# A change to a kernel

A Trainium2 kernel in Tile for eight cores. Each change is traced through the code before it is run; then its result is given, and at the end why.

## The inputs

From the reference program:

~~~python
kernel_name = 'mk_adj_resnorm_d2_adj_r2_ae2b60'
_drawn_inputs = setup_float32
def setup_float32(seed: int=0):
    np.random.seed(seed)
    _w = jnp.asarray
    def _rec_inputs():
        import jax
        import jax.numpy as jnp
        _gk = jax.random.key(0)
        x = -0.000929 + 1 * jax.random.normal(jax.random.fold_in(_gk, 1), (4096, 128), jnp.float32)
        _a = jax.random.bernoulli(jax.random.fold_in(_gk, 2), 0.00390625, (4096, 4096))
        _a = jnp.logical_or(_a, jnp.eye(4096, dtype=bool))
        _af = _a.astype(jnp.float32)
        _af = _af * jax.random.uniform(jax.random.fold_in(_gk, 3), (4096, 4096), jnp.float32, 0.05, 1)
        adj = _af
        return (x, adj)
    x, adj = _rec_inputs()
    def _L0_gnn_setup():
        import jax, jax.numpy as jnp
        import numpy as np
        N = 4096
        H = 128
        key = jax.random.key(0)
        k_x, k_A, k_W = jax.random.split(key, 3)
        x = jax.random.normal(k_x, (N, H), dtype=jnp.float32)
        A = jax.random.uniform(k_A, (N, N), dtype=jnp.float32)
        alpha = jnp.array([0.5], dtype=jnp.float32)
        bound = 1.0 / np.sqrt(H)
        W = jax.random.uniform(k_W, (H, H), dtype=jnp.float32, minval=-bound, maxval=bound)
        b = jnp.zeros((H,), dtype=jnp.float32)
        t = jnp.zeros((1,), dtype=jnp.float32)
        return {'t': t, 'x': x, 'A': A, 'alpha': alpha, 'W': W, 'b': b}
    _L0_gnn_all = _L0_gnn_setup()
    _L0_gnn_in = {k: v for k, v in _L0_gnn_all.items() if k in ('t', 'alpha', 'W', 'b')}
    del _L0_gnn_all
    def _L1_gnn_setup():
        import jax, jax.numpy as jnp
        import numpy as np
        K = 5
        TAU = 0.5
        N = 4096
        IN_DIM = 128
        OUT_DIM = 128
        def _cheb_coeff(k_order: int, tau: float) -> jnp.ndarray:
            ks = jnp.arange(k_order, dtype=jnp.float32)
            x_k = jnp.cos(jnp.pi * (ks + 0.5) / k_order)
            return 2.0 / k_order * jnp.exp(-tau * x_k)
        key = jax.random.key(0)
        k1, k2, k3 = jax.random.split(key, 3)
        x = jax.random.normal(k1, (N, IN_DIM), dtype=jnp.float32)
        laplacian = jax.random.normal(k2, (N, N), dtype=jnp.float32) / np.sqrt(N)
        limit = np.sqrt(6.0 / (IN_DIM + OUT_DIM))
        theta = jax.random.uniform(k3, (K, IN_DIM, OUT_DIM), dtype=jnp.float32, minval=-limit, maxval=limit)
        return {'x': x, 'laplacian': laplacian, 'theta': theta}
    _L1_gnn_all = _L1_gnn_setup()
    _L1_gnn_in = {k: v for k, v in _L1_gnn_all.items() if k in ('theta',)}
    del _L1_gnn_all
    return {'x': x, 'adj': adj, 'L0_gnn_t': _L0_gnn_in['t'], 'L0_gnn_alpha': _L0_gnn_in['alpha'], 'L0_gnn_W': _L0_gnn_in['W'], 'L0_gnn_b': _L0_gnn_in['b'], 'L1_gnn_theta': _L1_gnn_in['theta']}
def setup_float32(seed=0):
    import zlib
    import numpy as np
    out = dict(_drawn_inputs(seed))
    spreads = {'L0_gnn_b': (0.0, 0.1)}
    factors = {}
    for name, (base, spread) in spreads.items():
        noise = np.random.default_rng([zlib.crc32(name.encode()), seed]).standard_normal(out[name].shape)
        drawn = base * np.exp(spread * noise) if base else spread * noise
        out[name] = jnp.asarray(drawn.astype(out[name].dtype))
    for name, factor in factors.items():
        out[name] = (out[name] * factor).astype(out[name].dtype)
    return out
def setup_inputs():
    return {k: jnp.asarray(v).astype(jnp.bfloat16) for k, v in setup_float32(0).items()}
~~~

## The kernel

This version passes the check below.

~~~python
import math
from concourse import bass
from concourse import mybir
NC = 8
P = 128
D = 128
N = 4096
RPC = N // NC
IB = RPC // P
NCH = N // P
K = 5
TAU = 0.5
EPS = 1e-5
BF = mybir.dt.bfloat16
F32 = mybir.dt.float32
ALU = mybir.AluOpType
ACT = mybir.ActivationFunctionType
ENG = mybir.EngineType
def input_shard_spec():
    rows = (("core_a", "core_b", "hbm"), None)
    return {"adj": rows}
def _coeffs():
    return [2.0 / K * math.exp(-TAU * math.cos(math.pi * (k + 0.5) / K)) for k in range(K)]
def kernel(tc, ins, outs):
    nc = tc.nc
    x, adj = ins["x"], ins["adj"]
    W, bvec, alpha, theta = ins["L0_gnn_W"], ins["L0_gnn_b"], ins["L0_gnn_alpha"], ins["L1_gnn_theta"]
    out = outs[0]
    ck = _coeffs()
    LCH = 16
    with (
        tc.sbuf_pool(name="big", bufs=1) as big,
        tc.sbuf_pool(name="sm", bufs=1) as sm,
        tc.sbuf_pool(name="wk", bufs=4) as wk,
        tc.psum_pool(name="tps", bufs=4) as tps,
        tc.psum_pool(name="aps", bufs=1) as aps,
        tc.manual_schedule(engines={ENG.PE, ENG.DVE, ENG.Activation, ENG.Pool}),
    ):
        NR = NC // 2
        A = [[big.tile([P, 2 * RPC], BF, name=f"A{i}_{R}") for R in range(NR)] for i in range(IB)]
        AT = [[big.tile([P, 2, IB, P], BF, name=f"AT{i}_{R}") for R in range(NR)] for i in range(IB)]
        XS = [big.tile([P, 2, 2, 256], BF, name=f"XS{R}") for R in range(NR)]
        WX = D + 2
        xall = [big.tile([P, 2, IB, WX], BF, name=f"xall{R}") for R in range(NR)]
        x_sb = sm.tile([P, IB, D], BF, name="x_sb")
        w_sb = sm.tile([P, D], BF, name="w_sb")
        b_sb = sm.tile([P, D], BF, name="b_sb")
        a_sb = sm.tile([P, 1], BF, name="a_sb")
        th4_sb = sm.tile([P, D], BF, name="th4_sb")
        th_sb = sm.tile([P, K - 1, D], BF, name="th_sb")
        adj_v = adj[:, :].rearrange("(h p q) n -> h q p n", h=2, q=2)
        ident = sm.tile([P, P], BF, name="ident")
        warm = sm.tile([P, 512], BF, name="warm")
        eps_t = sm.tile([P, 1], F32, name="eps_t")
        sq = sm.tile([P, 1], F32, name="sq")
        nc.gpsimd.memset(ident[:], 0.0)
        nc.gpsimd.affine_select(
            out=ident[:], in_=ident[:], compare_op=ALU.not_equal, fill=1.0, base=0, pattern=[[-1, P]], channel_multiplier=1
        )
        nc.vector.memset(warm[:], 0.0)
        nc.vector.memset(eps_t[:], EPS)
        for R in range(NR):
            nc.vector.memset(xall[R][:, :, :, D:], 1.0)
        nc.scalar.dma_start(out=w_sb[:], in_=W[:, :])
        nc.scalar.dma_start(out=a_sb[:], in_=alpha[:].partition_broadcast(P))
        nc.scalar.activation(out=sq[:], in_=eps_t[:], func=ACT.Sqrt, bias=eps_t[:, 0:1])
        pid = nc.gpsimd.partition_id()
        nc.gpsimd.dma_start(
            out=x_sb[:].rearrange("p (h q) d -> p h (q d)", h=2),
            in_=x[bass.ds(pid * RPC, RPC), :].rearrange("(h p q) d -> p h (q d)", h=2, q=2),
        )
        def load_a(i, R, c0=0, c1=2 * RPC):
            nc.sync.dma_start(out=A[i][R][:, c0:c1], in_=adj_v[i // 2, i % 2, :, R * 2 * RPC + c0 : R * 2 * RPC + c1])
        def load_x(R):
            nc.sync.dma_start(
                out=XS[R][:],
                in_=x[R * 2 * RPC : (R + 1) * 2 * RPC, :].rearrange("(r h p q) d -> p r h (q d)", r=2, h=2, q=2),
            )
        load_a(0, 0, 0, RPC)
        load_a(0, 0, RPC, 2 * RPC)
        load_x(0)
        load_a(1, 0)
        load_a(0, 1)
        load_x(1)
        load_a(1, 1)
        load_a(2, 0)
        load_a(0, 2)
        load_x(2)
        load_a(1, 2)
        load_a(0, 3)
        load_x(3)
        load_a(1, 3)
        nc.sync.dma_start(out=b_sb[:], in_=bvec[:].partition_broadcast(P))
        load_a(2, 1)
        nc.sync.dma_start(out=th4_sb[:], in_=theta[K - 1, :, :])
        for i, R in [(2, 2), (2, 3), (3, 0), (3, 1), (3, 2), (3, 3)]:
            load_a(i, R)
        nc.sync.dma_start(out=th_sb[:], in_=theta[: K - 1, :, :].rearrange("k d o -> d k o"))
        wps = tps.tile([P, 512], F32, name="tp", tag="tp")
        def filler(n):
            for _ in range(n):
                nc.tensor.matmul(out=wps[:], lhsT=warm[:, :P], rhs=warm[:], start=True, stop=True)
        filler(6)
        a_f = sm.tile([P, 1], F32, name="a_f")
        oma = sm.tile([P, 1], F32, name="oma")
        xo = sm.tile([P, IB, D], F32, name="xo")
        eall = [big.tile([P, IB, NC, D], BF, name=f"eall{s}") for s in range(4)]
        yall = [big.tile([P, NC, 2, D], BF, name=f"yall{h}") for h in range(2)]
        ths = sm.tile([P, K, D], BF, name="ths")
        wT = sm.tile([P, D], BF, name="wT")
        x1b = sm.tile([P, IB, D], BF, name="x1b")
        x1T = sm.tile([P, RPC], BF, name="x1T")
        e = [sm.tile([P, IB, D], BF, name=f"e{s}") for s in range(4)]
        yb = sm.tile([P, IB, D], BF, name="yb")
        out_v = out[:, :].rearrange("(r h p q) d -> h p r q d", r=NC, h=2, q=2)
        with tc.collective(
            replica_groups=[list(range(NC))],
            shared_outs=[t[:] for t in yall + eall],
            sems=16 + 4,
        ) as cc:
            sem = cc.sems
            acc = [aps.tile([P, 512], F32, name=f"acc{i}", tag=f"acc{i}") for i in range(IB)]
            def T(i, R, eng):
                tp = tps.tile([P, 2, IB, P], BF, name="tp", tag="tp")
                for rr in range(2):
                    for g in range(IB):
                        c0 = rr * RPC + (g // 2) * 256 + g % 2
                        nc.tensor.transpose(out=tp[:, rr, g, :], in_=A[i][R][:, c0 : c0 + 255 : 2], identity=ident[:])
                if eng == "v":
                    nc.vector.tensor_copy(out=AT[i][R][:], in_=tp[:])
                else:
                    nc.scalar.copy(out=AT[i][R][:], in_=tp[:])
            def put_x(R, eng):
                e_ = nc.vector if eng == "v" else nc.gpsimd
                e_.tensor_copy(out=xall[R][:, :, :, :D], in_=XS[R][:].rearrange("p r h (q d) -> p r (h q) d", q=2))
            def w_transpose():
                tp = tps.tile([P, 1024], BF, name="tp", tag="tp")
                nc.tensor.transpose(out=tp[:, :P], in_=w_sb[:], identity=ident[:])
                nc.scalar.copy(out=wT[:], in_=tp[:, :P])
            def m0(i, R):
                for rr in range(2):
                    for g in range(IB):
                        nc.tensor.matmul(
                            out=acc[i][:, :WX], lhsT=AT[i][R][:, rr, g, :], rhs=xall[R][:, rr, g, :],
                            start=(R == 0 and rr == 0 and g == 0), stop=(R == NR - 1 and rr == 1 and g == IB - 1),
                        )
            def ln_stats(z):
                st = wk.tile([P, 6], F32, name="st", tag="st")
                mv = wk.tile([P, 2], F32, name="mv", tag="mv")
                rs = wk.tile([P, 1], F32, name="rs", tag="rs")
                nc.vector.bn_stats(out=st[:], in_=z)
                nc.vector.bn_aggr(out=mv[:], in_=st[:])
                nc.scalar.activation(out=rs[:], in_=mv[:, 1:2], func=ACT.Sqrt, bias=eps_t[:, 0:1])
                return mv, rs
            def ln_apply(z, dst, mv, rs):
                nc.vector.reciprocal(out=rs[:], in_=rs[:])
                nc.vector.tensor_scalar(out=dst, in0=z, scalar1=mv[:, 0:1], scalar2=rs[:, 0:1], op0=ALU.subtract, op1=ALU.mult)
            t0 = {}
            def tail0_a(i):
                ab = wk.tile([P, D], BF, name="ab", tag="ab")
                dgt = wk.tile([P, 1], F32, name="dgt", tag="dgt")
                inv = wk.tile([P, 1], F32, name="inv", tag="inv")
                nc.vector.scalar_tensor_tensor(
                    out=ab[:], in0=acc[i][:, :D], scalar=a_f[:, 0:1], in1=xo[:, i, :], op0=ALU.mult, op1=ALU.add
                )
                dg = dgt[:]
                nc.vector.tensor_scalar(
                    out=dg, in0=acc[i][:, D : D + 1], scalar1=a_f[:, 0:1], scalar2=oma[:, 0:1], op0=ALU.mult, op1=ALU.add
                )
                nc.vector.scalar_tensor_tensor(out=inv[:], in0=dg, scalar=0.0, in1=dg, op0=ALU.is_equal, op1=ALU.add)
                nc.vector.reciprocal(out=inv[:], in_=inv[:])
                nc.vector.scalar_tensor_tensor(out=inv[:], in0=dg, scalar=0.0, in1=inv[:], op0=ALU.not_equal, op1=ALU.mult)
                t0[i] = [ab, inv]
            def tail0_t(i):
                tp = tps.tile([P, 1024], BF, name="tp", tag="tp")
                nc.tensor.transpose(out=tp[:, :P], in_=t0[i][0][:], identity=ident[:])
                abT = wk.tile([P, D], BF, name="abT", tag="abT")
                nc.scalar.copy(out=abT[:], in_=tp[:, :P])
                t0[i].append(abT)
            def tail0_w(i):
                ab, inv, abT = t0[i]
                ps = tps.tile([P, 512], F32, name="tp", tag="tp")
                nc.tensor.matmul(out=ps[:, :D], lhsT=abT[:], rhs=wT[:], start=True, stop=True)
                u = wk.tile([P, D], F32, name="u", tag="u")
                z = wk.tile([P, D], F32, name="z", tag="z")
                nc.vector.scalar_tensor_tensor(out=u[:], in0=ps[:, :D], scalar=inv[:, 0:1], in1=b_sb[:], op0=ALU.mult, op1=ALU.add)
                nc.vector.scalar_tensor_tensor(out=z[:], in0=u[:], scalar=0.0, in1=x_sb[:, i, :], op0=ALU.max, op1=ALU.add)
                t0[i] = (z, *ln_stats(z[:]))
            def tail0_n(i):
                z, mv, rs = t0[i]
                ln_apply(z[:], x1b[:, i, :], mv, rs)
            def tx(i):
                tp = tps.tile([P, 1024], BF, name="tp", tag="tp")
                nc.tensor.transpose(out=tp[:, :P], in_=x1b[:, i, :], identity=ident[:])
                nc.scalar.copy(out=x1T[:, i * P : (i + 1) * P], in_=tp[:, :P])
            def send(s, i):
                inc = cc.remote_dma_broadcast_einops(
                    eall[s][:, i, :, :], e[s][:, i, :], remote_sem=sem[s * 4 + i], repeat="R p f -> S p R f"
                )
                cc.wait_inc(sem[s * 4 + i], inc, acquire=[eall[s][:, i, :, :]])
            def e4(i):
                ps = tps.tile([P, 512], F32, name="tp", tag="tp")
                nc.tensor.matmul(out=ps[:, :D], lhsT=x1T[:, i * P : (i + 1) * P], rhs=ths[:, 4, :], start=True, stop=True)
                nc.scalar.copy(out=e[0][:, i, :], in_=ps[:, :D])
                send(0, i)
            stage_acc = {}
            tt = sm.tile([P, IB, D], F32, name="tt")
            def pre_final(i):
                nc.gpsimd.tensor_scalar(out=tt[:, i, :], in0=e[2][:, i, :], scalar1=-0.5, scalar2=None, op0=ALU.mult)
                nc.gpsimd.tensor_tensor(out=tt[:, i, :], in0=tt[:, i, :], in1=x1b[:, i, :], op=ALU.add)
            def acc_mm(s, i, lhsT, rhs, stop):
                start = (s, i) not in stage_acc
                if start:
                    stage_acc[s, i] = aps.tile([P, 512], F32, name=f"acc{i}", tag=f"acc{i}")
                nc.tensor.matmul(out=stage_acc[s, i][:, :D], lhsT=lhsT, rhs=rhs, start=start, stop=stop)
            def base(s, i):
                acc_mm(s, i, x1T[:, i * P : (i + 1) * P], ths[:, 3 - s, :], False)
            def unit(s, i, g, last=False):
                for r in range(NC):
                    acc_mm(s, i, AT[i][r // 2][:, r % 2, g, :], eall[s][:, g, r, :], last and r == NC - 1)
            def fin(s, i):
                a = stage_acc[s, i][:, :D]
                if s == 0:
                    nc.vector.tensor_scalar(out=e[1][:, i, :], in0=a, scalar1=2.0, scalar2=None, op0=ALU.mult)
                elif s == 1:
                    nc.vector.scalar_tensor_tensor(out=e[2][:, i, :], in0=a, scalar=2.0, in1=e[0][:, i, :], op0=ALU.mult, op1=ALU.subtract)
                elif s == 2:
                    nc.vector.scalar_tensor_tensor(out=e[3][:, i, :], in0=e[1][:, i, :], scalar=-0.5, in1=a, op0=ALU.mult, op1=ALU.add)
                if s < 3:
                    send(s + 1, i)
                    return
                z2 = wk.tile([P, D], F32, name="z2", tag="z2")
                nc.vector.tensor_tensor(out=z2[:], in0=tt[:, i, :], in1=a, op=ALU.add)
                ln_apply(z2[:], yb[:, i, :], *ln_stats(z2[:]))
                inc = cc.remote_dma_broadcast_einops(yall[i // 2][:, :, i % 2, :], yb[:, i, :], remote_sem=sem[16 + i], repeat="R p f -> S p R f")
                cc.wait_inc(sem[16 + i], inc, acquire=[yall[i // 2][:, :, i % 2, :]])
                if i % 2 == 1:
                    nc.sync.dma_start(out=out_v[i // 2], in_=yall[i // 2][:])
            def small():
                nc.vector.tensor_copy(out=a_f[:], in_=a_sb[:])
                nc.vector.tensor_scalar(out=oma[:], in0=a_sb[:], scalar1=-1.0, scalar2=1.0, op0=ALU.mult, op1=ALU.add)
            def own_x():
                nc.vector.tensor_scalar(out=xo[:], in0=x_sb[:], scalar1=oma[:, 0:1], scalar2=None, op0=ALU.mult)
            def theta4():
                nc.gpsimd.tensor_scalar(out=ths[:, 4, :], in0=th4_sb[:], scalar1=2.0 * ck[4], scalar2=None, op0=ALU.mult)
            def thetas():
                for k in range(4):
                    nc.gpsimd.tensor_scalar(out=ths[:, k, :], in0=th_sb[:, k, :], scalar1=ck[k], scalar2=None, op0=ALU.mult)
            named = {"small": small, "own": own_x, "th4": theta4, "th": thetas, "W": w_transpose}
            tails = {"a": tail0_a, "t": tail0_t, "w": tail0_w, "n": tail0_n, "x": tx, "e": e4}
            order = """
                T00v W X0v m00 T10s T01v m10 X1v small m01 T11s T20v m11 own T02s m20 X2p T12v m02 T03s m12 X3p T13v
                m03 a0 T21s m13 t0 T22v a1 m21 w0 T23s t1 m22 th4 n0 T30v w1 m23 a2 x0 T31s t2 n1 m30 e0
                T32v x1 w2 m31 e1 T33s m32 n2 u00 x2 m33 a3 e2 u10 t3 u20 u30 w3 u01 th u11 u21 n3 u31 x3 u02 e3 u12 u22 u32
            """
            for o in order.split():
                if o in named:
                    named[o]()
                elif o[0] == "T":
                    T(int(o[1]), int(o[2]), o[3])
                elif o[0] == "X":
                    put_x(int(o[1]), o[2])
                elif o[0] == "m":
                    m0(int(o[1]), int(o[2]))
                elif o[0] == "u":
                    unit(0, int(o[1]), int(o[2]))
                else:
                    tails[o[0]](int(o[1]))
            for i in range(4):
                base(0, i)
            for i in range(4):
                unit(0, i, 3, last=True)
                fin(0, i)
            for s in range(1, 4):
                if s < 3:
                    pre = [(0, 0), (1, 0), (0, 1), (1, 1), (0, 2), (1, 2), (2, 0), (2, 1)]
                    post = [(0, 3), (1, 3), (2, 2), (2, 3), (3, 0), (3, 1), (3, 2), (3, 3)]
                else:
                    pre = [(0, 0), (1, 0), (0, 1), (1, 1), (0, 2), (1, 2), (2, 0)]
                    post = [(0, 3), (1, 3), (2, 1), (2, 2), (2, 3), (3, 0), (3, 1), (3, 2), (3, 3)]
                for i, g in pre:
                    unit(s, i, g)
                for i in range(4):
                    base(s, i)
                if s == 3:
                    for i in range(4):
                        pre_final(i)
                for i, g in post:
                    unit(s, i, g, last=(g == 3))
                    if g == 3:
                        fin(s, i)
~~~

## The check

Each version is built for the chip and then run in the instruction-level simulator with its race detector on. The run must end, and the outputs must be finite and agree with the reference within bounds. A version can fail by a data race, a semaphore race, a deadlock, NaN or inf, wrong values, a read of memory that it has not written, or a refusal by the build. The simulator fills memory that was never written with NaN and refuses most reads of bytes that still belong to an earlier tile. Tile gives a tile its slot at its first write; tiles of one tag take their slots in the order in which the code first writes them, while other ready work may be reordered; a deadlock over slots is found when the kernel is built.

## Change 1, to the kernel above

~~~diff
--- before.py
+++ after.py
@@ -19,6 +19,128 @@
 def input_shard_spec():
     rows = (("core_a", "core_b", "hbm"), None)
     return {"adj": rows}
+NR = NC // 2
+LOADS = "A00a A00b X0 A10 A01 X1 A11 A20 A02 X2 A12 A03 X3 A13 b A21 t4 A22 A23 A30 A31 A32 A33 th".split()
+COST = {"A": 794, "X": 794, "b": 182, "t4": 182, "th": 728}
+def plan(loads=LOADS, first=9866, own_at=15000):
+    arrive, t, idx = {}, first, {}
+    for n, l in enumerate(loads):
+        c = COST.get(l) or COST[l[0]] / (2 if l[-1] in "ab" and len(l) == 4 else 1)
+        t += c
+        if n == 1:
+            t += 240
+        if t > own_at and "own" not in arrive:
+            t += 397
+            arrive["own"] = t + 1600
+        arrive[l.rstrip("ab") if len(l) == 4 else l] = t + 1270
+        idx[l[:3]] = n
+    steps = {}
+    def add(name, eng, dur, deps, prio, alloc=False, frees=None, at=0):
+        engs = dur if isinstance(dur, dict) else {eng: dur}
+        steps[name] = dict(engs=engs, deps=deps, prio=prio, alloc=alloc, frees=frees, at=at)
+    PE_V, V_PE, VV = 190, 170, 130
+    add(("small",), "v", 140, [], -50, at=13500)
+    add(("xd",), "p", 700, [], -30, at=own_at)
+    add(("own",), "v", 396, [(("small",), VV), (("xd",), 0)], -50, at=arrive["own"])
+    add(("W",), "t", 66, [], 3.5, alloc=True, at=12400)
+    add(("Wc",), "s", 158, [(("W",), PE_V)], -60, frees=("W",))
+    add(("th4",), "v", 100, [], -10, at=arrive["t4"])
+    for k in range(K - 1):
+        add(("th", k), "v", 100, [], 50 - k, at=arrive["th"])
+    for R in range(NR):
+        if R < 2:
+            add(("X", R), "v", 335, [], -40, at=arrive[f"X{R}"])
+        else:
+            add(("X", R), "p", 976, [], -40, at=arrive[f"X{R}"])
+    for i in range(IB):
+        for R in range(NR):
+            n = idx[f"A{i}{R}"]
+            add(("T", i, R), "t", 528, [], n - 1.5, alloc=True, at=arrive[f"A{i}{R}"])
+            add(("V", i, R), None, {"v": 598, "s": 904}, [(("T", i, R), PE_V)], n, frees=("T", i, R))
+            deps = [(("V", i, R), V_PE), (("X", R), V_PE)]
+            if R:
+                deps.append((("m", i, R - 1), 0))
+            add(("m", i, R), "t", 540, deps, max(n, idx[f"X{R}"]))
+        last = ("m", i, NR - 1)
+        c = -100 + i
+        add(("ab", i), "v", 263, [(last, PE_V), (("own",), VV)], c)
+        add(("dg", i), "v", 186, [(last, PE_V), (("small",), VV), (("ab", i), 0)], c)
+        add(("i1", i), "v", 70, [(("dg", i), VV)], c + 5)
+        add(("i2", i), "v", 75, [(("i1", i), VV)], c + 5)
+        add(("i3", i), "v", 70, [(("i2", i), VV)], c + 5)
+        add(("tt", i), "t", 66, [(("ab", i), V_PE)], c, alloc=True)
+        add(("tc", i), "s", 158, [(("tt", i), PE_V)], c, frees=("tt", i))
+        add(("w", i), "t", 66, [(("tc", i), V_PE), (("Wc",), V_PE)], c, alloc=True)
+        add(("u", i), "v", 263, [(("w", i), PE_V), (("i3", i), VV)], c, frees=("w", i))
+        add(("z", i), "v", 202, [(("u", i), VV)], c)
+        add(("bs", i), "v", 202, [(("z", i), VV)], c)
+        add(("ba", i), "v", 75, [(("bs", i), VV)], c)
+        add(("sq", i), "s", 188, [(("ba", i), VV)], c)
+        add(("rc", i), "v", 75, [(("sq", i), VV)], c)
+        add(("ap", i), "v", 256, [(("rc", i), VV)], c)
+        add(("x1", i), "t", 66, [(("ap", i), V_PE)], c, alloc=True)
+        add(("xc", i), "s", 158, [(("x1", i), PE_V)], c, frees=("x1", i))
+        add(("e4", i), "t", 66, [(("xc", i), V_PE), (("th4",), V_PE)], c, alloc=True)
+        add(("ec", i), "s", 158, [(("e4", i), PE_V)], c, frees=("e4", i))
+        add(("send", 0, i), "p", 150, [(("ec", i), 100)], c)
+    pre = [(0, 0), (1, 0), (0, 1), (1, 1), (0, 2), (1, 2), (2, 0), (2, 1)]
+    post = [(0, 3), (1, 3), (2, 2), (2, 3), (3, 0), (3, 1), (3, 2), (3, 3)]
+    for s in range(4):
+        for i in range(IB):
+            dep = [(("fin", s - 1, i), V_PE)] if s else [(("dg", i), V_PE)]
+            add(("base", s, i), "t", 66, dep + [(("xc", i), V_PE), (("th", 3 - s), V_PE)], 1000 + 100 * s + 10 + i / 10)
+            for g in range(IB):
+                o = (pre + post).index((i, g))
+                if s == 0:
+                    o = g * 4 + i
+                o += 10 if o >= 8 else 0
+                d = [(("send", s, g), 2250)] + ([(("V", i, R), V_PE) for R in range(NR)] if s == 0 else [])
+                for hf in range(2):
+                    add(("unit", s, i, g, hf), "t", 264, dep + d, 1000 + 100 * s + o)
+            parts = [(("unit", s, i, g, hf), PE_V) for g in range(IB) for hf in range(2)] + [(("base", s, i), PE_V)]
+            c = -200 + i
+            if s < 3:
+                add(("fin", s, i), "v", 263, parts, c)
+                add(("send", s + 1, i), "p", 150, [(("fin", s, i), 100)], c)
+            else:
+                add(("pf", i), "p", 900, [(("fin", 1, i), VV), (("ap", i), VV)], 100 + i, at=0)
+                add(("fin", 3, i), "v", 202, parts + [(("pf", i), VV)], c)
+                add(("fbs", i), "v", 202, [(("fin", 3, i), VV)], c)
+                add(("fba", i), "v", 75, [(("fbs", i), VV)], c)
+                add(("fsq", i), "s", 188, [(("fba", i), VV)], c)
+                add(("frc", i), "v", 75, [(("fsq", i), VV)], c)
+                add(("fap", i), "v", 256, [(("frc", i), VV)], c)
+                add(("fsend", i), "p", 150, [(("fap", i), 100)], c)
+    free = {"t": 11900, "v": 9500, "s": 12000, "p": 9500}
+    started, ended, ring, order = {}, {}, [], []
+    todo = dict(steps)
+    rank = {n: j for j, n in enumerate(steps)}
+    freed_by = {st["frees"]: n for n, st in steps.items() if st["frees"]}
+    while todo:
+        best = None
+        for name, st in todo.items():
+            if any(d not in ended for d, _ in st["deps"]):
+                continue
+            ready = max([st["at"]] + [ended[d] + l for d, l in st["deps"]])
+            if st["alloc"] and len(ring) >= 4:
+                rel = freed_by[ring[-4]]
+                if rel not in ended:
+                    continue
+                ready = max(ready, ended[rel] + 150)
+            for e, dur in st["engs"].items():
+                begin = max(ready, free[e])
+                key = (begin, st["prio"], begin + dur, rank[name])
+                if best is None or key < best[0]:
+                    best = (key, name, e, begin, dur)
+        _, name, e, begin, dur = best
+        started[name], ended[name] = begin, begin + dur
+        free[e] = begin + dur
+        if todo[name]["alloc"]:
+            ring.append(name)
+        order.append((begin, name, e))
+        del todo[name]
+    order.sort(key=lambda o: o[0])
+    return order, ended
 def _coeffs():
     return [2.0 / K * math.exp(-TAU * math.cos(math.pi * (k + 0.5) / K)) for k in range(K)]
 def kernel(tc, ins, outs):
@@ -36,7 +158,6 @@
         tc.psum_pool(name="aps", bufs=1) as aps,
         tc.manual_schedule(engines={ENG.PE, ENG.DVE, ENG.Activation, ENG.Pool}),
     ):
-        NR = NC // 2
         A = [[big.tile([P, 2 * RPC], BF, name=f"A{i}_{R}") for R in range(NR)] for i in range(IB)]
         AT = [[big.tile([P, 2, IB, P], BF, name=f"AT{i}_{R}") for R in range(NR)] for i in range(IB)]
         XS = [big.tile([P, 2, 2, 256], BF, name=f"XS{R}") for R in range(NR)]
@@ -50,14 +171,14 @@
         th_sb = sm.tile([P, K - 1, D], BF, name="th_sb")
         adj_v = adj[:, :].rearrange("(h p q) n -> h q p n", h=2, q=2)
         ident = sm.tile([P, P], BF, name="ident")
-        warm = sm.tile([P, 512], BF, name="warm")
+        warm = sm.tile([P, P], BF, name="warm")
         eps_t = sm.tile([P, 1], F32, name="eps_t")
         sq = sm.tile([P, 1], F32, name="sq")
+        nc.vector.memset(warm[:], 0.0)
         nc.gpsimd.memset(ident[:], 0.0)
         nc.gpsimd.affine_select(
             out=ident[:], in_=ident[:], compare_op=ALU.not_equal, fill=1.0, base=0, pattern=[[-1, P]], channel_multiplier=1
         )
-        nc.vector.memset(warm[:], 0.0)
         nc.vector.memset(eps_t[:], EPS)
         for R in range(NR):
             nc.vector.memset(xall[R][:, :, :, D:], 1.0)
@@ -65,10 +186,6 @@
         nc.scalar.dma_start(out=a_sb[:], in_=alpha[:].partition_broadcast(P))
         nc.scalar.activation(out=sq[:], in_=eps_t[:], func=ACT.Sqrt, bias=eps_t[:, 0:1])
         pid = nc.gpsimd.partition_id()
-        nc.gpsimd.dma_start(
-            out=x_sb[:].rearrange("p (h q) d -> p h (q d)", h=2),
-            in_=x[bass.ds(pid * RPC, RPC), :].rearrange("(h p q) d -> p h (q d)", h=2, q=2),
-        )
         def load_a(i, R, c0=0, c1=2 * RPC):
             nc.sync.dma_start(out=A[i][R][:, c0:c1], in_=adj_v[i // 2, i % 2, :, R * 2 * RPC + c0 : R * 2 * RPC + c1])
         def load_x(R):
@@ -76,31 +193,23 @@
                 out=XS[R][:],
                 in_=x[R * 2 * RPC : (R + 1) * 2 * RPC, :].rearrange("(r h p q) d -> p r h (q d)", r=2, h=2, q=2),
             )
-        load_a(0, 0, 0, RPC)
-        load_a(0, 0, RPC, 2 * RPC)
-        load_x(0)
-        load_a(1, 0)
-        load_a(0, 1)
-        load_x(1)
-        load_a(1, 1)
-        load_a(2, 0)
-        load_a(0, 2)
-        load_x(2)
-        load_a(1, 2)
-        load_a(0, 3)
-        load_x(3)
-        load_a(1, 3)
-        nc.sync.dma_start(out=b_sb[:], in_=bvec[:].partition_broadcast(P))
-        load_a(2, 1)
-        nc.sync.dma_start(out=th4_sb[:], in_=theta[K - 1, :, :])
-        for i, R in [(2, 2), (2, 3), (3, 0), (3, 1), (3, 2), (3, 3)]:
-            load_a(i, R)
-        nc.sync.dma_start(out=th_sb[:], in_=theta[: K - 1, :, :].rearrange("k d o -> d k o"))
+        for l in LOADS:
+            if l[0] == "A":
+                c0, c1 = {"a": (0, RPC), "b": (RPC, 2 * RPC)}.get(l[3:], (0, 2 * RPC))
+                load_a(int(l[1]), int(l[2]), c0, c1)
+            elif l[0] == "X":
+                load_x(int(l[1]))
+            elif l == "b":
+                nc.sync.dma_start(out=b_sb[:], in_=bvec[:].partition_broadcast(P))
+            elif l == "t4":
+                nc.sync.dma_start(out=th4_sb[:], in_=theta[K - 1, :, :])
+            else:
+                nc.sync.dma_start(out=th_sb[:], in_=theta[: K - 1, :, :].rearrange("k d o -> d k o"))
         wps = tps.tile([P, 512], F32, name="tp", tag="tp")
         def filler(n):
             for _ in range(n):
-                nc.tensor.matmul(out=wps[:], lhsT=warm[:, :P], rhs=warm[:], start=True, stop=True)
-        filler(6)
+                nc.tensor.matmul(out=wps[:, :P], lhsT=warm[:], rhs=warm[:], start=True, stop=True)
+        filler(26)
         a_f = sm.tile([P, 1], F32, name="a_f")
         oma = sm.tile([P, 1], F32, name="oma")
         xo = sm.tile([P, IB, D], F32, name="xo")
@@ -120,172 +229,163 @@
         ) as cc:
             sem = cc.sems
             acc = [aps.tile([P, 512], F32, name=f"acc{i}", tag=f"acc{i}") for i in range(IB)]
-            def T(i, R, eng):
-                tp = tps.tile([P, 2, IB, P], BF, name="tp", tag="tp")
+            tmp = {}
+            def ps_bf():
+                return tps.tile([P, 1024], BF, name="tp", tag="tp")
+            def ps_f():
+                return tps.tile([P, 512], F32, name="tp", tag="tp")
+            def work(name, cols, dt=F32):
+                return wk.tile([P, cols], dt, name=name, tag=name)
+            def small(e):
+                nc.vector.tensor_copy(out=a_f[:], in_=a_sb[:])
+                nc.vector.tensor_scalar(out=oma[:], in0=a_sb[:], scalar1=-1.0, scalar2=1.0, op0=ALU.mult, op1=ALU.add)
+            def own(e):
+                nc.vector.tensor_scalar(out=xo[:], in0=x_sb[:], scalar1=oma[:, 0:1], scalar2=None, op0=ALU.mult)
+            def T(e, i, R):
+                tp = tmp["T", i, R] = ps_bf()
                 for rr in range(2):
                     for g in range(IB):
                         c0 = rr * RPC + (g // 2) * 256 + g % 2
-                        nc.tensor.transpose(out=tp[:, rr, g, :], in_=A[i][R][:, c0 : c0 + 255 : 2], identity=ident[:])
-                if eng == "v":
-                    nc.vector.tensor_copy(out=AT[i][R][:], in_=tp[:])
+                        k = rr * IB + g
+                        nc.tensor.transpose(out=tp[:, k * P : (k + 1) * P], in_=A[i][R][:, c0 : c0 + 255 : 2], identity=ident[:])
+            def V(e, i, R):
+                dst, src = AT[i][R][:].rearrange("p r g f -> p (r g f)"), tmp["T", i, R][:]
+                if e == "v":
+                    nc.vector.tensor_copy(out=dst, in_=src)
                 else:
-                    nc.scalar.copy(out=AT[i][R][:], in_=tp[:])
-            def put_x(R, eng):
-                e_ = nc.vector if eng == "v" else nc.gpsimd
-                e_.tensor_copy(out=xall[R][:, :, :, :D], in_=XS[R][:].rearrange("p r h (q d) -> p r (h q) d", q=2))
-            def w_transpose():
-                tp = tps.tile([P, 1024], BF, name="tp", tag="tp")
-                nc.tensor.transpose(out=tp[:, :P], in_=w_sb[:], identity=ident[:])
-                nc.scalar.copy(out=wT[:], in_=tp[:, :P])
-            def m0(i, R):
+                    nc.scalar.copy(out=dst, in_=src)
+            def xd(e):
+                nc.gpsimd.dma_start(
+                    out=x_sb[:].rearrange("p (h q) d -> p h (q d)", h=2),
+                    in_=x[bass.ds(pid * RPC, RPC), :].rearrange("(h p q) d -> p h (q d)", h=2, q=2),
+                )
+            def X(e, R):
+                eng = nc.vector if e == "v" else nc.gpsimd
+                eng.tensor_copy(out=xall[R][:, :, :, :D], in_=XS[R][:].rearrange("p r h (q d) -> p r (h q) d", q=2))
+            def W_(e):
+                tmp["W"] = ps_bf()
+                nc.tensor.transpose(out=tmp["W"][:, :P], in_=w_sb[:], identity=ident[:])
+            def Wc(e):
+                nc.scalar.copy(out=wT[:], in_=tmp["W"][:, :P])
+            def th4(e):
+                nc.vector.tensor_scalar(out=ths[:, 4, :], in0=th4_sb[:], scalar1=2.0 * ck[4], scalar2=None, op0=ALU.mult)
+            def th(e, k):
+                nc.vector.tensor_scalar(out=ths[:, k, :], in0=th_sb[:, k, :], scalar1=ck[k], scalar2=None, op0=ALU.mult)
+            def m(e, i, R):
                 for rr in range(2):
                     for g in range(IB):
                         nc.tensor.matmul(
                             out=acc[i][:, :WX], lhsT=AT[i][R][:, rr, g, :], rhs=xall[R][:, rr, g, :],
                             start=(R == 0 and rr == 0 and g == 0), stop=(R == NR - 1 and rr == 1 and g == IB - 1),
                         )
-            def ln_stats(z):
-                st = wk.tile([P, 6], F32, name="st", tag="st")
-                mv = wk.tile([P, 2], F32, name="mv", tag="mv")
-                rs = wk.tile([P, 1], F32, name="rs", tag="rs")
-                nc.vector.bn_stats(out=st[:], in_=z)
-                nc.vector.bn_aggr(out=mv[:], in_=st[:])
-                nc.scalar.activation(out=rs[:], in_=mv[:, 1:2], func=ACT.Sqrt, bias=eps_t[:, 0:1])
-                return mv, rs
-            def ln_apply(z, dst, mv, rs):
-                nc.vector.reciprocal(out=rs[:], in_=rs[:])
-                nc.vector.tensor_scalar(out=dst, in0=z, scalar1=mv[:, 0:1], scalar2=rs[:, 0:1], op0=ALU.subtract, op1=ALU.mult)
-            t0 = {}
-            def tail0_a(i):
-                ab = wk.tile([P, D], BF, name="ab", tag="ab")
-                dgt = wk.tile([P, 1], F32, name="dgt", tag="dgt")
-                inv = wk.tile([P, 1], F32, name="inv", tag="inv")
+            def ab(e, i):
+                tmp["ab", i] = work("ab", D, BF)
                 nc.vector.scalar_tensor_tensor(
-                    out=ab[:], in0=acc[i][:, :D], scalar=a_f[:, 0:1], in1=xo[:, i, :], op0=ALU.mult, op1=ALU.add
-                )
-                dg = dgt[:]
+                    out=tmp["ab", i][:], in0=acc[i][:, :D], scalar=a_f[:, 0:1], in1=xo[:, i, :], op0=ALU.mult, op1=ALU.add
+                )
+            def dg(e, i):
+                tmp["dg", i], tmp["inv", i] = work("dg", 1), work("inv", 1)
                 nc.vector.tensor_scalar(
-                    out=dg, in0=acc[i][:, D : D + 1], scalar1=a_f[:, 0:1], scalar2=oma[:, 0:1], op0=ALU.mult, op1=ALU.add
-                )
-                nc.vector.scalar_tensor_tensor(out=inv[:], in0=dg, scalar=0.0, in1=dg, op0=ALU.is_equal, op1=ALU.add)
-                nc.vector.reciprocal(out=inv[:], in_=inv[:])
-                nc.vector.scalar_tensor_tensor(out=inv[:], in0=dg, scalar=0.0, in1=inv[:], op0=ALU.not_equal, op1=ALU.mult)
-                t0[i] = [ab, inv]
-            def tail0_t(i):
-                tp = tps.tile([P, 1024], BF, name="tp", tag="tp")
-                nc.tensor.transpose(out=tp[:, :P], in_=t0[i][0][:], identity=ident[:])
-                abT = wk.tile([P, D], BF, name="abT", tag="abT")
-                nc.scalar.copy(out=abT[:], in_=tp[:, :P])
-                t0[i].append(abT)
-            def tail0_w(i):
-                ab, inv, abT = t0[i]
-                ps = tps.tile([P, 512], F32, name="tp", tag="tp")
-                nc.tensor.matmul(out=ps[:, :D], lhsT=abT[:], rhs=wT[:], start=True, stop=True)
-                u = wk.tile([P, D], F32, name="u", tag="u")
-                z = wk.tile([P, D], F32, name="z", tag="z")
-                nc.vector.scalar_tensor_tensor(out=u[:], in0=ps[:, :D], scalar=inv[:, 0:1], in1=b_sb[:], op0=ALU.mult, op1=ALU.add)
-                nc.vector.scalar_tensor_tensor(out=z[:], in0=u[:], scalar=0.0, in1=x_sb[:, i, :], op0=ALU.max, op1=ALU.add)
-                t0[i] = (z, *ln_stats(z[:]))
-            def tail0_n(i):
-                z, mv, rs = t0[i]
-                ln_apply(z[:], x1b[:, i, :], mv, rs)
-            def tx(i):
-                tp = tps.tile([P, 1024], BF, name="tp", tag="tp")
-                nc.tensor.transpose(out=tp[:, :P], in_=x1b[:, i, :], identity=ident[:])
-                nc.scalar.copy(out=x1T[:, i * P : (i + 1) * P], in_=tp[:, :P])
-            def send(s, i):
+                    out=tmp["dg", i][:], in0=acc[i][:, D : D + 1], scalar1=a_f[:, 0:1], scalar2=oma[:, 0:1], op0=ALU.mult, op1=ALU.add
+                )
+            def i1(e, i):
+                d_ = tmp["dg", i][:]
+                nc.vector.scalar_tensor_tensor(out=tmp["inv", i][:], in0=d_, scalar=0.0, in1=d_, op0=ALU.is_equal, op1=ALU.add)
+            def i2(e, i):
+                nc.vector.reciprocal(out=tmp["inv", i][:], in_=tmp["inv", i][:])
+            def i3(e, i):
+                v_ = tmp["inv", i][:]
+                nc.vector.scalar_tensor_tensor(out=v_, in0=tmp["dg", i][:], scalar=0.0, in1=v_, op0=ALU.not_equal, op1=ALU.mult)
+            def tt_(e, i):
+                tmp["abp", i] = ps_bf()
+                nc.tensor.transpose(out=tmp["abp", i][:, :P], in_=tmp["ab", i][:], identity=ident[:])
+            def tc_(e, i):
+                tmp["abT", i] = work("abT", D, BF)
+                nc.scalar.copy(out=tmp["abT", i][:], in_=tmp["abp", i][:, :P])
+            def w(e, i):
+                tmp["wp", i] = ps_f()
+                nc.tensor.matmul(out=tmp["wp", i][:, :D], lhsT=tmp["abT", i][:], rhs=wT[:], start=True, stop=True)
+            def u(e, i):
+                tmp["u", i] = work("u", D)
+                nc.vector.scalar_tensor_tensor(
+                    out=tmp["u", i][:], in0=tmp["wp", i][:, :D], scalar=tmp["inv", i][:, 0:1], in1=b_sb[:], op0=ALU.mult, op1=ALU.add
+                )
+            def z(e, i):
+                tmp["z", i] = work("z", D)
+                nc.vector.scalar_tensor_tensor(out=tmp["z", i][:], in0=tmp["u", i][:], scalar=0.0, in1=x_sb[:, i, :], op0=ALU.max, op1=ALU.add)
+            def bs(e, i, k="z"):
+                tmp["st", i] = work("st", 6)
+                nc.vector.bn_stats(out=tmp["st", i][:], in_=tmp[k, i][:])
+            def ba(e, i):
+                tmp["mv", i], tmp["rs", i] = work("mv", 2), work("rs", 1)
+                nc.vector.bn_aggr(out=tmp["mv", i][:], in_=tmp["st", i][:])
+            def sq_(e, i):
+                nc.scalar.activation(out=tmp["rs", i][:], in_=tmp["mv", i][:, 1:2], func=ACT.Sqrt, bias=eps_t[:, 0:1])
+            def rc(e, i):
+                nc.vector.reciprocal(out=tmp["rs", i][:], in_=tmp["rs", i][:])
+            def ap(e, i, k="z", dst=None):
+                nc.vector.tensor_scalar(
+                    out=(dst or x1b)[:, i, :], in0=tmp[k, i][:], scalar1=tmp["mv", i][:, 0:1], scalar2=tmp["rs", i][:, 0:1],
+                    op0=ALU.subtract, op1=ALU.mult,
+                )
+            def x1(e, i):
+                tmp["xp", i] = ps_bf()
+                nc.tensor.transpose(out=tmp["xp", i][:, :P], in_=x1b[:, i, :], identity=ident[:])
+            def xc(e, i):
+                nc.scalar.copy(out=x1T[:, i * P : (i + 1) * P], in_=tmp["xp", i][:, :P])
+            def e4(e, i):
+                tmp["ep", i] = ps_f()
+                nc.tensor.matmul(out=tmp["ep", i][:, :D], lhsT=x1T[:, i * P : (i + 1) * P], rhs=ths[:, 4, :], start=True, stop=True)
+            def ec(eng, i):
+                nc.scalar.copy(out=e[0][:, i, :], in_=tmp["ep", i][:, :D])
+            def send(eng, s, i):
                 inc = cc.remote_dma_broadcast_einops(
                     eall[s][:, i, :, :], e[s][:, i, :], remote_sem=sem[s * 4 + i], repeat="R p f -> S p R f"
                 )
                 cc.wait_inc(sem[s * 4 + i], inc, acquire=[eall[s][:, i, :, :]])
-            def e4(i):
-                ps = tps.tile([P, 512], F32, name="tp", tag="tp")
-                nc.tensor.matmul(out=ps[:, :D], lhsT=x1T[:, i * P : (i + 1) * P], rhs=ths[:, 4, :], start=True, stop=True)
-                nc.scalar.copy(out=e[0][:, i, :], in_=ps[:, :D])
-                send(0, i)
-            stage_acc = {}
+            group = {}
+            def piece(s, i):
+                if (s, i) not in group:
+                    group[s, i] = [aps.tile([P, 512], F32, name=f"acc{i}", tag=f"acc{i}"), 0]
+                group[s, i][1] += 1
+                return group[s, i][0][:, :D], group[s, i][1] == 1, group[s, i][1] == 9
+            def base(eng, s, i):
+                o, first, last = piece(s, i)
+                nc.tensor.matmul(out=o, lhsT=x1T[:, i * P : (i + 1) * P], rhs=ths[:, 3 - s, :], start=first, stop=last)
+            def unit(eng, s, i, g, hf):
+                o, first, last = piece(s, i)
+                for r in range(4 * hf, 4 * hf + 4):
+                    nc.tensor.matmul(
+                        out=o, lhsT=AT[i][r // 2][:, r % 2, g, :], rhs=eall[s][:, g, r, :],
+                        start=first and r % 4 == 0, stop=last and r % 4 == 3,
+                    )
             tt = sm.tile([P, IB, D], F32, name="tt")
-            def pre_final(i):
+            def pf(eng, i):
                 nc.gpsimd.tensor_scalar(out=tt[:, i, :], in0=e[2][:, i, :], scalar1=-0.5, scalar2=None, op0=ALU.mult)
                 nc.gpsimd.tensor_tensor(out=tt[:, i, :], in0=tt[:, i, :], in1=x1b[:, i, :], op=ALU.add)
-            def acc_mm(s, i, lhsT, rhs, stop):
-                start = (s, i) not in stage_acc
-                if start:
-                    stage_acc[s, i] = aps.tile([P, 512], F32, name=f"acc{i}", tag=f"acc{i}")
-                nc.tensor.matmul(out=stage_acc[s, i][:, :D], lhsT=lhsT, rhs=rhs, start=start, stop=stop)
-            def base(s, i):
-                acc_mm(s, i, x1T[:, i * P : (i + 1) * P], ths[:, 3 - s, :], False)
-            def unit(s, i, g, last=False):
-                for r in range(NC):
-                    acc_mm(s, i, AT[i][r // 2][:, r % 2, g, :], eall[s][:, g, r, :], last and r == NC - 1)
-            def fin(s, i):
-                a = stage_acc[s, i][:, :D]
+            def fin(eng, s, i):
+                a = group[s, i][0][:, :D]
                 if s == 0:
                     nc.vector.tensor_scalar(out=e[1][:, i, :], in0=a, scalar1=2.0, scalar2=None, op0=ALU.mult)
                 elif s == 1:
                     nc.vector.scalar_tensor_tensor(out=e[2][:, i, :], in0=a, scalar=2.0, in1=e[0][:, i, :], op0=ALU.mult, op1=ALU.subtract)
                 elif s == 2:
                     nc.vector.scalar_tensor_tensor(out=e[3][:, i, :], in0=e[1][:, i, :], scalar=-0.5, in1=a, op0=ALU.mult, op1=ALU.add)
-                if s < 3:
-                    send(s + 1, i)
-                    return
-                z2 = wk.tile([P, D], F32, name="z2", tag="z2")
-                nc.vector.tensor_tensor(out=z2[:], in0=tt[:, i, :], in1=a, op=ALU.add)
-                ln_apply(z2[:], yb[:, i, :], *ln_stats(z2[:]))
+                else:
+                    tmp["z2", i] = work("z2", D)
+                    nc.vector.tensor_tensor(out=tmp["z2", i][:], in0=tt[:, i, :], in1=a, op=ALU.add)
+            def fsend(eng, i):
                 inc = cc.remote_dma_broadcast_einops(yall[i // 2][:, :, i % 2, :], yb[:, i, :], remote_sem=sem[16 + i], repeat="R p f -> S p R f")
                 cc.wait_inc(sem[16 + i], inc, acquire=[yall[i // 2][:, :, i % 2, :]])
                 if i % 2 == 1:
                     nc.sync.dma_start(out=out_v[i // 2], in_=yall[i // 2][:])
-            def small():
-                nc.vector.tensor_copy(out=a_f[:], in_=a_sb[:])
-                nc.vector.tensor_scalar(out=oma[:], in0=a_sb[:], scalar1=-1.0, scalar2=1.0, op0=ALU.mult, op1=ALU.add)
-            def own_x():
-                nc.vector.tensor_scalar(out=xo[:], in0=x_sb[:], scalar1=oma[:, 0:1], scalar2=None, op0=ALU.mult)
-            def theta4():
-                nc.gpsimd.tensor_scalar(out=ths[:, 4, :], in0=th4_sb[:], scalar1=2.0 * ck[4], scalar2=None, op0=ALU.mult)
-            def thetas():
-                for k in range(4):
-                    nc.gpsimd.tensor_scalar(out=ths[:, k, :], in0=th_sb[:, k, :], scalar1=ck[k], scalar2=None, op0=ALU.mult)
-            named = {"small": small, "own": own_x, "th4": theta4, "th": thetas, "W": w_transpose}
-            tails = {"a": tail0_a, "t": tail0_t, "w": tail0_w, "n": tail0_n, "x": tx, "e": e4}
-            order = """
-                T00v W X0v m00 T10s T01v m10 X1v small m01 T11s T20v m11 own T02s m20 X2p T12v m02 T03s m12 X3p T13v
-                m03 a0 T21s m13 t0 T22v a1 m21 w0 T23s t1 m22 th4 n0 T30v w1 m23 a2 x0 T31s t2 n1 m30 e0
-                T32v x1 w2 m31 e1 T33s m32 n2 u00 x2 m33 a3 e2 u10 t3 u20 u30 w3 u01 th u11 u21 n3 u31 x3 u02 e3 u12 u22 u32
-            """
-            for o in order.split():
-                if o in named:
-                    named[o]()
-                elif o[0] == "T":
-                    T(int(o[1]), int(o[2]), o[3])
-                elif o[0] == "X":
-                    put_x(int(o[1]), o[2])
-                elif o[0] == "m":
-                    m0(int(o[1]), int(o[2]))
-                elif o[0] == "u":
-                    unit(0, int(o[1]), int(o[2]))
-                else:
-                    tails[o[0]](int(o[1]))
-            for i in range(4):
-                base(0, i)
-            for i in range(4):
-                unit(0, i, 3, last=True)
-                fin(0, i)
-            for s in range(1, 4):
-                if s < 3:
-                    pre = [(0, 0), (1, 0), (0, 1), (1, 1), (0, 2), (1, 2), (2, 0), (2, 1)]
-                    post = [(0, 3), (1, 3), (2, 2), (2, 3), (3, 0), (3, 1), (3, 2), (3, 3)]
-                else:
-                    pre = [(0, 0), (1, 0), (0, 1), (1, 1), (0, 2), (1, 2), (2, 0)]
-                    post = [(0, 3), (1, 3), (2, 1), (2, 2), (2, 3), (3, 0), (3, 1), (3, 2), (3, 3)]
-                for i, g in pre:
-                    unit(s, i, g)
-                for i in range(4):
-                    base(s, i)
-                if s == 3:
-                    for i in range(4):
-                        pre_final(i)
-                for i, g in post:
-                    unit(s, i, g, last=(g == 3))
-                    if g == 3:
-                        fin(s, i)
+            emit = {
+                "small": small, "own": own, "T": T, "V": V, "xd": xd, "X": X, "W": W_, "Wc": Wc, "th4": th4, "th": th, "m": m,
+                "ab": ab, "dg": dg, "i1": i1, "i2": i2, "i3": i3, "tt": tt_, "tc": tc_, "w": w, "u": u, "z": z,
+                "bs": bs, "ba": ba, "sq": sq_, "rc": rc, "ap": ap, "x1": x1, "xc": xc, "e4": e4, "ec": ec,
+                "send": send, "base": base, "unit": unit, "pf": pf, "fin": fin, "fsend": fsend,
+                "fbs": lambda eng, i: bs(eng, i, "z2"), "fba": ba, "fsq": sq_, "frc": rc,
+                "fap": lambda eng, i: ap(eng, i, "z2", yb),
+            }
+            for _, (name, *args), eng in plan()[0]:
+                emit[name](eng, *args)
~~~

### Trace

1. The hunks, in order.
   - Module level: adds `NR`, `LOADS`, `COST` and `plan()`, a list scheduler that returns (begin, name, engine) sorted by begin.
   - The local `NR` goes.
   - `warm` shrinks to [128,128] and its memset moves ahead of `ident`.
   - The `x_sb` DMA leaves the prologue for `xd`.
   - The loads become a loop over `LOADS`.
   - `filler(26)` writes `wps[:, :P]`.
   - The body becomes small emitters sharing a dict `tmp`. Tag `tp` has 4 slots, `acc0..3` have 1 each, and `wk` tags have 4.
   - Theta scaling moves from Pool to the vector engine.
   - `stage_acc` becomes `group` with a count of 9.
   - The final loop emits whatever `plan()` returns.

2. Do the loads match? `LOADS` reads A00a, A00b, X0, A10, A01, X1, A11, A20, A02, X2, A12, A03, X3, A13, b, A21, t4, A22, A23, A30 to A33, th, which is the old sequence. `l[3:]` gives "a" for A00a, so columns 0 to 512; "b" gives 512 to 1024; "" gives 0 to 1024. "b", "t4" and "th" reach their own branches. Same bytes, same destinations.

3. Does `plan()` run in Python? `COST.get("A00a")` is None, so `COST["A"]/2` = 397. "A10" fails the length test and costs 794. `arrive` gets "A00" by `rstrip("ab")`, and `idx["A00"]` comes from `l[:3]`. `t` starts at 9866 and passes 15000 after a handful of loads, so `arrive["own"]` exists. `pre + post` holds all 16 (i, g) pairs, so `index` never fails. Keys are numeric tuples ending in a unique rank. No lookup is missing.

4. Can the planner stall with `best` None? An alloc step waits only for the release of `ring[-4]`. The releases are V for T, Wc for W, tc for tt, u for w, xc for x1 and ec for e4. Apart from its own tile's producer, `u` also needs `i3`, which hangs from `dg`; none of these needs a later alloc. So the release of a placed tile can always be scheduled, and the loop finishes.

5. Does emission follow dependencies? Each begin is at least `ended[d] + l`, and durations are positive, so begin(d) < begin(step) strictly. A sort by begin therefore emits every listed predecessor first. The question left is whether a real read lacks a listed dependency.

6. Layer 0 reads, one by one.
   - `own` reads `x_sb` (dep xd) and `oma` (dep small).
   - `ab` reads `acc[i]` (dep m(i,3)), `xo` (own) and `a_f` (small, through own).
   - `m(i,R)` needs V(i,R), X(R) and m(i,R-1), so the start matmul at R=0 comes first and stop comes at R=3.
   - `u` reads `wp`, `inv` (i3) and `b_sb`, which the prologue DMA writes.
   - `z` reads `x_sb`, reached through u, w, tc, tt, ab, own and xd.
   - `w` needs Wc, and `e4` needs th4 and xc.
   
   Every writer is earlier in emission.

7. Chebyshev reads. `unit(s,i,g,hf)` needs send(s,g), and for s=0 also all V(i,R). `base` needs xc(i) and th(3-s), with keys 0..3 present. `fin(1,i)` reads `e[0]`, written by ec(i) before send(0,i). `fin(2,i)` reads `e[1]` from fin(0,i). `pf(i)` reads `e[2]` and `x1b` with deps fin(1,i) and ap(i), and `fin(3,i)` depends on pf(i). These are closed by the `deps` lists.

8. The accumulation count. For each (s,i) there are 8 units (4 g times 2 halves) and 1 base: 9. Trip 1 gives `first` True, and only r%4==0 gets start. A middle trip, say 5, has both flags False. Trip 9 sets `last`, and only r%4==3 gets stop. If base comes first, it starts alone. `fin` depends on all nine, so stop precedes the read. Each group owns bank `acc{i}`, so one group's start cannot clear another group's bits; the Trainium skill's PSUM page makes that clearing bank-wide per quadrant.

9. Does the next `acc{i}` tile arrive too early? Its first write is a unit or base with dep dg(i) for s=0, and dg follows ab, the other reader of `acc[i]`. For s>0 the dep is fin(s-1,i). All readers of the old tile are emitted before the first write of the new one. With one slot per tag this leaves no cycle.

10. Slots of `tp`. `wps` takes one; the 26 fillers are its only accesses, so it is released after them. Later allocs are all on PE, where begins never decrease, so emission order equals ring order. Tile n is emitted after the release of tile n-4, as `ring[-4]` demands. In-order engines then meet a topological list, which cannot deadlock.

11. `wk` tags: `ab`, `dg`, `inv`, `abT`, `u`, `z` and `z2` have four tiles each. `st`, `mv` and `rs` have eight, and the last four begin after fin(3,i). `tmp["mv",i]` is overwritten by fba(i), far later than ap(i), since fin(3,i) depends on pf(i), which depends on ap(i). `rs` is obtained in `ba` and first written by `sq_`, before `rc`.

12. Shapes. `ps_bf()` is 1024 bf16, 2 KiB, one bank. In T, k = rr*4+g runs 0, ..., 7, with columns 0:128 up to 896:1024. V flattens `AT` as (r g f), the same order. The transposes write even-length unit-step runs at aligned offsets. `warm[:]` is [128,128], and the output `wps[:, :P]` is 128 fp32. Its memset precedes the fillers.

13. Name clashes. Emitters `T`, `V`, `th4`, `ab` and the like take a parameter `e`, but none of them indexes the list. `ec`, `send`, `pf` and `fin` use `eng` and so see the list `e`. `tt_`, `tc_`, `W_` and `sq_` avoid `tt`, `tc`, `W` and `sq`. `x` is untouched for `xd`. `dst or x1b` takes a tile's truth value; an ordinary object is true, and how the tile class defines it is not printed.

14. The output DMA: fsend(1) issues `out_v[0]` from `yall[0]`, and that needs fsend(0)'s `wait_inc` emitted earlier. No dep says so. Does timing give it? The g=3 units of stage 3 become ready together, at send(3,3)+2250. Priorities are 18 for (0,3), 19 for (1,3), 21 for (2,3) and 25 for (3,3), and both halves of a unit share a priority. So fin(3,0) leads fin(3,1) by about 528 ns. Each chain has the same steps, ties go to lower c = -200+i, and its vector work is about 810 ns. Chain 1 would need to gain some 500 ns against a favoured chain, while each intervening vector op costs at most 256. Pool ties also go to fsend(0). For 2 and 3 the gap is four more units, about 1056 ns or more. Order 0,1 and 2,3 holds by the numbers.

15. Sends and semaphores. Indices s*4+i cover 0..15 and 16+i covers 16..19, each used once. `plan()` is deterministic, so all eight cores emit one order; each `wait_inc` follows its own send, so no core waits ahead of sending. `xd` begins near 15000, long before any send, and its readers are ordered by Tile. `pf` stays on Pool, SBUF only. Theta on the vector engine uses the same legal form as other `tensor_scalar` calls.

16. Weighing: apart from step 14's read of `yall`, no unlisted read, slot cycle or bank overlap was found. The riskiest access is the `out_v[i // 2]` read of `yall`, closed by `c = -200 + i` and the unit priorities through `o`. A smaller doubt is `dst or x1b`. The forecast is a pass.

Verdict before the run: it passes the check (chance of passing: 87 in 100).

### Result

The version passed the check.

## Why change 1 passed

A near version read memory that it had not written, or went out of bounds:

~~~text
concourse.bass_interp.WorkerFailure: Worker process crashed during simulation: 1 (exit code 1), 2 (exit code 1), 3 (exit code 1), 4 (exit code 1), 5 (exit code 1), 6 (exit code 1), 7 (exit code 1), 8 (exit code 1)
Worker 1 raised RuntimeError: Attempt to read data for sbuf tensor x_sb_151 (id: 46) accessed memory that's uninitialized
(The other workers' errors are in this exception's `raised`, and on stderr.)
~~~

From that version to this one (the hunks that bear on the fault; 3 others are left out):

~~~diff
--- before.py
+++ after.py
@@ -41,10 +41,11 @@
     PE_V, V_PE, VV = 190, 170, 130
     add(("small",), "v", 140, [], -50, at=13500)
-    add(("own",), "v", 396, [(("small",), VV)], -50, at=arrive["own"])
+    add(("xd",), "p", 700, [], -30, at=own_at)
+    add(("own",), "v", 396, [(("small",), VV), (("xd",), 0)], -50, at=arrive["own"])
     add(("W",), "t", 66, [], 3.5, alloc=True, at=12400)
     add(("Wc",), "s", 158, [(("W",), PE_V)], -60, frees=("W",))
-    add(("th4",), "p", 492, [], -10, at=arrive["t4"])
+    add(("th4",), "v", 100, [], -10, at=arrive["t4"])
     for k in range(K - 1):
-        add(("th", k), "p", 492, [], 50 - k, at=arrive["th"])
+        add(("th", k), "v", 100, [], 50 - k, at=arrive["th"])
     for R in range(NR):
         if R < 2:
@@ -253,4 +255,9 @@
                 else:
                     nc.scalar.copy(out=dst, in_=src)
+            def xd(e):
+                nc.gpsimd.dma_start(
+                    out=x_sb[:].rearrange("p (h q) d -> p h (q d)", h=2),
+                    in_=x[bass.ds(pid * RPC, RPC), :].rearrange("(h p q) d -> p h (q d)", h=2, q=2),
+                )
             def X(e, R):
                 eng = nc.vector if e == "v" else nc.gpsimd
@@ -374,5 +381,5 @@
                     nc.sync.dma_start(out=out_v[i // 2], in_=yall[i // 2][:])
             emit = {
-                "small": small, "own": own, "T": T, "V": V, "X": X, "W": W_, "Wc": Wc, "th4": th4, "th": th, "m": m,
+                "small": small, "own": own, "T": T, "V": V, "xd": xd, "X": X, "W": W_, "Wc": Wc, "th4": th4, "th": th, "m": m,
                 "ab": ab, "dg": dg, "i1": i1, "i2": i2, "i3": i3, "tt": tt_, "tc": tc_, "w": w, "u": u, "z": z,
                 "bs": bs, "ba": ba, "sq": sq_, "rc": rc, "ap": ap, "x1": x1, "xc": xc, "e4": e4, "ec": ec,
@@ -383,7 +390,2 @@
             for _, (name, *args), eng in plan()[0]:
                 emit[name](eng, *args)
-                if (name, *args) == ("X", 2):
-                    nc.gpsimd.dma_start(
-                        out=x_sb[:].rearrange("p (h q) d -> p h (q d)", h=2),
-                        in_=x[bass.ds(pid * RPC, RPC), :].rearrange("(h p q) d -> p h (q d)", h=2, q=2),
-                    )
~~~

The easiest break was `x_sb`: the change takes its DMA out of the prologue, so some emitted step must write it before `own` and `z` read it. The line that keeps this right is `add(("own",), "v", 396, [(("small",), VV), (("xd",), 0)], -50, at=arrive["own"])`. `xd` lasts 700, so its begin is strictly below that of `own`; after `order.sort(key=lambda o: o[0])`, `emit` traces the DMA first. Tile then sees a write followed by a read and adds the wait. `z` follows through `u`, `w`, `tc`, `tt`, `ab` and `own`.

The near version had `add(("own",), "v", 396, [(("small",), VV)], -50, at=arrive["own"])` and issued the DMA only after `if (name, *args) == ("X", 2):`. Nothing in the plan tied `own` to that point. If `own` begins before `X` 2, its read of `x_sb` is traced with no earlier writer, so no wait exists. The message reports a read of `x_sb_151` that is uninitialized; it does not name the reader, likely `own`'s `tensor_scalar`. The rule comes from the code and the message: an arrival estimate such as `arrive["own"]` is no dependency; the writer must be traced before the reader, which a listed dependency (its own or one through other steps) or tracing it ahead of all the planned steps ensures.

On a chip. No chip run of this version is shown, and a pass in the simulator leaves that open.

The trace in hindsight. The forecast was right. Step 6 decided it: "`own` reads `x_sb` (dep xd)"; step 5 gives the strict begin order it rests on.

Step 8 is true of this plan but leaves out a case of the code at "Trip 9 sets `last`, and only r%4==3 gets stop": a `base` on trip 9 would take `stop=last` on its one matmul. `base` has priority offset 10 to 10.3 and the g=3 units have at least 18, and `base` is ready before them, so trip 9 is a unit here. The count of 9 stands, 8 halves plus 1 base.

Step 14 is miscounted at "four more units, about 1056 ns or more": at the 528 ns it gives one (i, g) unit, four take about 2112 ns, and the gap falls to 528 ns if (3,0) to (3,2) ran before the g=3 units were ready; the order it concludes stands. Step 16 ranked `yall` as riskiest, on step 14's estimated durations; the near run shows the moved `x_sb` writer was the weaker place. The pass settles, for the simulator, the emission order of `fsend` and the `dst or x1b` doubt of step 13, which rested on an unprinted class.

To carry over. When a hand-written order is replaced by one sorted from a planner, check, for every tile whose DMA is no longer issued ahead of the planned steps, that the step issuing its DMA is itself a planned step and a listed dependency of the first reader; a predicted arrival time is not one.
